# A change to a kernel

A Trainium2 kernel in raw Bass. Each change is traced through the code before it is run; then its result is given, and at the end why.

## The inputs

From the reference program:

~~~python
kernel_name = 'mk_macaron_d1_jaxref_r4_484ca6'
~~~

The reference program's inputs, by name, type and shape:

~~~text
L0_attn_x: float32 [32, 512, 256]
L0_attn_Wq: float32 [256, 256]
L0_attn_Wk: float32 [256, 256]
L0_attn_Wv: float32 [256, 256]
L0_attn_Wf: float32 [256, 256]
L0_attn_g_norm_w: float32 [64]
L0_attn_Wo: float32 [256, 256]
L0_ffn_m1: float32 [256, 64]
L0_ffn_m2: float32 [64, 16, 64]
L0_ffn_mb: float32 [16, 64]
L0_ffn_w1: float32 [256, 16, 64]
L0_ffn_w2: float32 [64, 16, 256]
L0_ffn_b2: float32 [256]
~~~

## The kernel

This version passes the check below. Parts that the changes do not touch are left out, as marked.

~~~python
from contextlib import ExitStack
import concourse.bass as bass
from concourse import mybir
P = 128
class Tile:
    def __init__(self, n0, base, tiles, i=None, unroll=2):
        self.n = n0 if i is None else i * unroll + n0
        self.row = self.n - base
        self.slot = n0 % 2
        self.half = n0 // 2 if i is None else i * (unroll // 2) + n0 // 2
        self.ring = n0 % 4
        self.chunk = (n0 - base) % 4
        self.seq = (n0 - base) // 4 if i is None else i * (unroll // 4) + (n0 - base) // 4
        self.last = base + tiles
    def has(self, lag):
        return not isinstance(self.n, int) or 0 <= self.n - lag < self.last
def after(eng, sem, tile, lag=0):
    if tile.has(lag):
        eng.wait_ge(sem, tile.n + (1 - lag))
def after_dma(eng, sems, tile, lag=0):
    if tile.has(lag):
        eng.wait_ge(sems[tile.slot], tile.half * 16 + 16 * (1 - lag // 2))
def after_ring_dma(eng, sems, tile, lag=0):
    if tile.has(lag):
        eng.wait_ge(sems[tile.ring], tile.seq * 16 + 16 * (1 - lag // 4))
def pipeline(eng, stages, tiles, base, unroll, longest_lag):
    stages = [(*entry, 0)[:3] for entry in stages]
    low = min(o for _, o, _ in stages)
    high = max(o for _, o, _ in stages)
    def step(s, i=None):
        for stage, offset, extra in stages:
            if i is not None or 0 <= s + offset < tiles + extra:
                stage(Tile(base + s + offset, base, tiles, i, unroll))
    start = -(-(longest_lag - low) // unroll) * unroll
    trips = max((tiles - high - start) // unroll, 0)
    for s in range(-high, start):
        step(s)
    if trips:
        with eng.Fori(0, trips) as i:
            for s in range(unroll):
                step(start + s, i)
    for s in range(start + trips * unroll, tiles - low):
        step(s)
def build(nc, a, out, tiles, d_model, d_ff, d2, d_low, heads):
    f32, f16, bf16 = mybir.dt.float32, mybir.dt.float16, mybir.dt.bfloat16
    ALU = mybir.AluOpType
    ACT = mybir.ActivationFunctionType
    AX = mybir.AxisListType
    KD = d_model // P
    KF = d_ff // P
    GROUPS = d_ff // d2
    BANK = 512
    EPS = 1e-5
    S_LOW = 64.0
    S_UP = 64.0
    S_DOWN = 16.0
    FFN_SCALE = 0.5 / (S_UP * S_DOWN)
    FLOOR = -3.0e38
    FAR_BELOW = -(2.0 ** 40)
    S_ATT = 64.0
    HD = d_model // heads
    PAIRS = d_model // P
    CHUNKS = 4
    GATE = 1.0 / 8.0
    QK_SCALE = float(HD) ** -0.5
    MIDDLE = P // 2
    ctx = ExitStack()
    with ctx:
        def sb(name, shape, dt=f32):
            return ctx.enter_context(nc.sbuf_tensor(name, shape, dt))
        def sem(name):
            return ctx.enter_context(nc.semaphore(name))
        def pair(name):
            return [sem(f"{name}0"), sem(f"{name}1")]
        def four(name):
            return [sem(f"{name}{r}") for r in range(4)]
        def psum(scope, name, cols, dt=f32):
            return scope.enter_context(nc.psum_tensor(name, [P, cols], dt))
        ident16 = sb("ident16", [P, P], f16)
        far_ident = sb("far_ident", [P, P], bf16)
        w1_hl = sb("w1_hl", [P, 2, KD, d_ff], f16)
        w2_hl = sb("w2_hl", [P, 2, KF, d_model], f16)
        m1_hl = sb("m1_hl", [P, 2, KD, P], f16)
        m2_high2 = sb("m2_high2", [P, d_ff], f16)
        m2_low_mb = sb("m2_low_mb", [P, d_ff], f16)
        half_b2 = sb("half_b2", [P, d_model])
        restart = sb("restart", [P, d_ff])
        minus_half = sb("minus_half", [P, 1])
        eps_col = sb("eps_col", [P, 1])
        eps_sum_col = sb("eps_sum_col", [P, 1])
        ident32 = sb("ident32", [P, P])
# ... lines 92 to 103 left out
        var_eps = sb("var_eps", [P, 2, 1])
        rstd = sb("rstd", [P, 2, 1])
        xc = sb("xc", [P, 2, d_model])
        xn_hl = sb("xn_hl", [P, 2, 2, d_model], f16)
        xT_hl = sb("xT_hl", [P, 4, 2, KD, P], f16)
        step = sb("step", [P, GROUPS, d2 + 2], bf16)
        low_h1 = sb("low_h1", [P, 2, P], f16)
        names = ["w1", "w2", "m1", "m2", "mb"]
        loaded = {n: sem(f"loaded_{n}") for n in names + ["b2", "wqkfv", "wo", "g"]}
        mb_rows_placed = sem("mb_rows_placed")
        ident_zeroed, ident_made = sem("ident_zeroed"), sem("ident_made")
        far_zeroed = sem("far_zeroed")
        consts_set = sem("consts_set")
        highs_made, lows_made = sem("highs_made"), sem("lows_made")
        mb_chain = sem("mb_chain")
        masks_zeroed, masks_made, wo_scaled = sem("masks_zeroed"), sem("masks_made"), sem("wo_scaled")
        with ExitStack() as staging:
            def st(name, shape, dt=f32):
                return staging.enter_context(nc.sbuf_tensor(name, shape, dt))
            w1_f = st("w1_f", [P, KD, d_ff])
            w2_f = st("w2_f", [P, KF, d_model])
            m1_f = st("m1_f", [P, KD, P])
            m2_f = st("m2_f", [P, d_ff])
            mb_f = st("mb_f", [1, d_ff])
            mb_rest = st("mb_rest", [1, 2, d_ff])
            mb_parts = st("mb_parts", [1, 3, d_ff], f16)
            b2_f = st("b2_f", [P, d_model])
            wqkfv_f = st("wqkfv_f", [P, KD, 4, d_model])
            wo_f = st("wo_f", [P, KD, d_model])
            g_f = st("g_f", [P, 1])
            tri_f = st("tri_f", [P, P])
            half_f = st("half_f", [P, P])
            with nc.Block() as block:
                @block.sync
                def _(sp):
                    sp.dma_start(m1_f[:, :, 0:d_low],
                                 a["m1"].rearrange("(k p) l -> p k l", p=P)).then_inc(loaded["m1"], 16)
                    sp.dma_start(m1_f[:, :, d_low:P],
                                 a["m1"].rearrange("(k p) l -> p k l", p=P)).then_inc(loaded["m1"], 16)
                    for h in range(2):
                        sp.dma_start(m2_f[h * d_low:(h + 1) * d_low, :],
                                     a["m2"].rearrange("l x y -> l (x y)")).then_inc(loaded["m2"], 16)
                    sp.dma_start(mb_f[:, :], a["mb"].rearrange("(a x) y -> a (x y)", a=1)).then_inc(loaded["mb"], 16)
                    sp.dma_start(w1_f[:, :, :],
                                 a["w1"].rearrange("(k p) x y -> p k (x y)", p=P)).then_inc(loaded["w1"], 16)
                    for h in range(2):
                        sp.dma_start(w2_f[h * d2:(h + 1) * d2, :, :],
                                     a["w2"].rearrange("y (c h) d -> h y c d", h=2)[h]).then_inc(loaded["w2"], 16)
                    sp.dma_start(b2_f[:, :], a["b2"].rearrange("(a d) -> a d", a=1).broadcast_to([P, d_model])
                                 ).then_inc(loaded["b2"], 16)
                    for n, w in enumerate(("Wq", "Wk", "Wv", "Wf")):
                        sp.dma_start(wqkfv_f[:, :, n], a[w].rearrange("(k p) d -> p k d", p=P)
                                     ).then_inc(loaded["wqkfv"], 16)
                    sp.dma_start(wo_f[:, :, :], a["Wo"].rearrange("(k p) d -> p k d", p=P)).then_inc(loaded["wo"], 16)
                    for h in range(P // HD):
                        sp.dma_start(g_f[h * HD:(h + 1) * HD, :], a["g"].rearrange("(v a) -> v a", a=1)
                                     ).then_inc(loaded["g"], 16)
                    sp.wait_ge(mb_chain, 5)
                    sp.wait_ge(consts_set, 1)
                    sp.dma_start(m2_low_mb[d_low:d_low + 3, :], mb_parts[0:1, :, :]).then_inc(mb_rows_placed, 16)
                    sp.wait_ge(mb_rows_placed, 16)
                @block.gpsimd
                def _(pool):
                    nc.gpsimd.memset(ident16[:, :], 0.0).then_inc(ident_zeroed, 1)
                    pool.wait_ge(ident_zeroed, 1)
                    nc.gpsimd.affine_select(out=ident16[:, :], in_=ident16[:, :], compare_op=ALU.not_equal,
                                            fill=1.0, base=0, pattern=[[-1, P]],
                                            channel_multiplier=1).then_inc(ident_made, 1)
                    nc.gpsimd.memset(far_ident[:, :], 0.0).then_inc(far_zeroed, 1)
                    pool.wait_ge(far_zeroed, 1)
                    nc.gpsimd.affine_select(out=far_ident[:, :], in_=far_ident[:, :], compare_op=ALU.not_equal,
                                            fill=FAR_BELOW, base=0, pattern=[[-1, P]],
                                            channel_multiplier=1).then_inc(ident_made, 1)
                    nc.gpsimd.memset(minus_half[:, :], -0.5)
                    nc.gpsimd.memset(eps_col[:, :], EPS)
                    nc.gpsimd.memset(eps_sum_col[:, :], EPS * HD)
                    nc.gpsimd.memset(restart[:, :], 0.0).then_inc(ident_zeroed, 1)
                    pool.wait_ge(ident_zeroed, 2)
                    nc.gpsimd.memset(restart[:, 0:d_ff:d2], FLOOR).then_inc(ident_made, 1)
                    nc.gpsimd.memset(ident32[:, :], 0.0).then_inc(masks_zeroed, 1)
                    pool.wait_ge(masks_zeroed, 1)
                    nc.gpsimd.affine_select(out=ident32[:, :], in_=ident32[:, :], compare_op=ALU.not_equal,
                                            fill=1.0, base=0, pattern=[[-1, P]],
                                            channel_multiplier=1).then_inc(masks_made, 1)
                    nc.gpsimd.memset(causal[:, :], 1.0).then_inc(masks_zeroed, 1)
                    pool.wait_ge(masks_zeroed, 2)
                    nc.gpsimd.affine_select(out=causal[:, :], in_=causal[:, :], compare_op=ALU.is_ge,
                                            fill=0.0, base=0, pattern=[[1, P]],
                                            channel_multiplier=-1).then_inc(masks_made, 1)
                    nc.gpsimd.memset(half_f[:, :], 1.0).then_inc(masks_zeroed, 1)
                    pool.wait_ge(masks_zeroed, 3)
                    nc.gpsimd.affine_select(out=half_f[:, :], in_=half_f[:, :], compare_op=ALU.is_ge,
                                            fill=0.0, base=MIDDLE - 1, pattern=[[0, P]],
                                            channel_multiplier=-1).then_inc(masks_made, 1)
                    pool.wait_ge(masks_made, 3)
                    nc.gpsimd.tensor_scalar(early16[:, :], half_f[:, :], GATE, None, ALU.mult)
                    nc.gpsimd.tensor_scalar(late16[:, :], half_f[:, :], -GATE, GATE, ALU.mult, ALU.add)
                    nc.gpsimd.tensor_tensor(tri_f[:, :], causal[:, :], half_f[:, :],
                                            ALU.subtract).then_inc(masks_made, 1)
                    pool.wait_ge(masks_made, 4)
                    nc.gpsimd.tensor_scalar(ramp16[:, :], tri_f[:, :], GATE, None, ALU.mult)
                    nc.gpsimd.memset(own_head[:, :], 0.0).then_inc(masks_zeroed, 1)
                    pool.wait_ge(masks_zeroed, 4)
                    for h in range(P // HD):
                        nc.gpsimd.memset(own_head[h * HD:(h + 1) * HD, h * HD:(h + 1) * HD], 1.0
                                         ).then_inc(masks_made, 1)
                @block.scalar
                def _(act):
                    nc.scalar.preload_act_table_set("natural_log_exp_and_others")
                    act.wait_ge(loaded["m1"], 32)
                    nc.scalar.activation(m1_hl[:, 0], m1_f[:, :, :], ACT.Copy, scale=S_LOW).then_inc(highs_made, 1)
                    act.wait_ge(loaded["m2"], 32)
                    nc.scalar.activation(m2_high2[:, :], m2_f[:, :], ACT.Copy, scale=S_LOW).then_inc(highs_made, 1)
                    act.wait_ge(loaded["w1"], 16)
                    nc.scalar.activation(w1_hl[:, 0], w1_f[:, :, :], ACT.Copy, scale=S_UP).then_inc(highs_made, 1)
                    act.wait_ge(loaded["w2"], 32)
                    nc.scalar.activation(w2_hl[:, 0], w2_f[:, :, :], ACT.Copy, scale=S_DOWN).then_inc(highs_made, 1)
                    act.wait_ge(loaded["b2"], 16)
                    nc.scalar.activation(half_b2[:, :], b2_f[:, :], ACT.Copy, scale=0.5).then_inc(highs_made, 1)
                    act.wait_ge(loaded["wqkfv"], 64)
                    nc.scalar.activation(wqkfv_hl[:, 0], wqkfv_f[:, :, :, :].rearrange("p k n d -> p k (n d)"),
                                         ACT.Copy, scale=S_ATT).then_inc(highs_made, 1)
                    act.wait_ge(wo_scaled, 1)
                    nc.scalar.activation(wo_hl[:, 0], wo_f[:, :, :], ACT.Copy, scale=S_ATT).then_inc(highs_made, 1)
                @block.vector
                def _(dve):
                    nc.vector.memset(step[:, :, :], 0.0)
                    nc.vector.memset(m2_low_mb[d_low:P, :], 0.0).then_inc(consts_set, 1)
                    nc.vector.memset(low_h1[d_low:P, :, :], S_LOW)
                    dve.wait_ge(loaded["mb"], 16)
                    nc.vector.tensor_scalar(mb_parts[:, 0], mb_f[:, :], S_LOW, None, ALU.mult).then_inc(mb_chain, 1)
                    dve.wait_ge(mb_chain, 1)
                    nc.vector.scalar_tensor_tensor(mb_rest[:, 0], mb_f[:, :], S_LOW, mb_parts[:, 0],
                                                   ALU.mult, ALU.subtract).then_inc(mb_chain, 1)
                    dve.wait_ge(mb_chain, 2)
                    nc.vector.tensor_copy(mb_parts[:, 1], mb_rest[:, 0]).then_inc(mb_chain, 1)
                    dve.wait_ge(mb_chain, 3)
                    nc.vector.tensor_sub(mb_rest[:, 1], mb_rest[:, 0], mb_parts[:, 1]).then_inc(mb_chain, 1)
                    dve.wait_ge(mb_chain, 4)
                    nc.vector.tensor_copy(mb_parts[:, 2], mb_rest[:, 1]).then_inc(mb_chain, 1)
                    dve.wait_ge(highs_made, 1)
                    nc.vector.scalar_tensor_tensor(m1_hl[:, 1], m1_f[:, :, :], S_LOW, m1_hl[:, 0],
                                                   ALU.mult, ALU.subtract)
                    dve.wait_ge(highs_made, 2)
                    nc.vector.scalar_tensor_tensor(m2_low_mb[0:d_low, :], m2_f[0:d_low, :], S_LOW,
                                                   m2_high2[0:d_low, :], ALU.mult, ALU.subtract)
                    dve.wait_ge(highs_made, 3)
                    nc.vector.scalar_tensor_tensor(w1_hl[:, 1], w1_f[:, :, :], S_UP, w1_hl[:, 0],
                                                   ALU.mult, ALU.subtract)
                    dve.wait_ge(highs_made, 4)
                    nc.vector.scalar_tensor_tensor(w2_hl[:, 1], w2_f[:, :, :], S_DOWN, w2_hl[:, 0],
                                                   ALU.mult, ALU.subtract)
                    dve.wait_ge(highs_made, 6)
                    nc.vector.scalar_tensor_tensor(wqkfv_hl[:, 1],
                                                   wqkfv_f[:, :, :, :].rearrange("p k n d -> p k (n d)"), S_ATT,
                                                   wqkfv_hl[:, 0], ALU.mult, ALU.subtract)
                    dve.wait_ge(loaded["wo"], 16)
                    dve.wait_ge(loaded["g"], 32)
                    nc.vector.tensor_scalar(wo_f[:, :, :], wo_f[:, :, :], g_f[:, :], None,
                                            ALU.mult).then_inc(wo_scaled, 1)
                    dve.wait_ge(highs_made, 7)
                    nc.vector.scalar_tensor_tensor(wo_hl[:, 1], wo_f[:, :, :], S_ATT, wo_hl[:, 0],
                                                   ALU.mult, ALU.subtract)
        class Norm:
# ... lines 268 to 274 left out
            def load(self, sp, t, src_t):
                after(sp, self.centred, t, lag=2)
                sp.dma_start(x_in[:, t.slot], src_t[t.row]).then_inc(self.loaded[t.slot], 16)
            def stats(self, dve, t):
                after(dve, self.centred, t, lag=2)
                after(dve, self.var_eps_made, t, lag=2)
                after_dma(dve, self.loaded, t)
                nc.vector.bn_stats(stats[:, t.slot], x_in[:, t.slot]).then_inc(self.stats_made, 1)
            def aggregate(self, dve, t):
                if isinstance(t.n, int):
                    after(dve, self.stats_made, t)
                nc.vector.bn_aggr(moments[:, t.slot], stats[:, t.slot]).then_inc(self.moments_made, 1)
            def centre(self, pool, t):
# ... lines 288 to 294 left out
                nc.gpsimd.tensor_tensor(xc[:, t.slot], x_in[:, t.slot],
                                        moments[:, t.slot, 0:1].broadcast_to([P, d_model]), ALU.subtract).then_inc(self.centred, 1)
            def high(self, act, t):
                after(act, self.rstd_made, t)
                after(act, self.centred, t)
                after(act, self.xT_done, t, lag=2)
                nc.scalar.activation(xn_hl[:, t.slot, 0], xc[:, t.slot], ACT.Copy,
                                     scale=rstd[:, t.slot]).then_inc(self.high_made, 1)
            def low(self, dve, t):
                after(dve, self.high_made, t)
                nc.vector.scalar_tensor_tensor(xn_hl[:, t.slot, 1], xc[:, t.slot], rstd[:, t.slot],
                                               xn_hl[:, t.slot, 0], ALU.mult,
                                               ALU.subtract).then_inc(self.low_made, 1)
            def transpose(self, pe, t, xT_ps):
                after(pe, self.low_made, t)
                after(pe, self.xT_made, t, lag=1)
                for part in range(2):
                    for k in range(KD):
                        at = (part * KD + k) * P
                        last = nc.tensor.transpose(xT_ps[:, at:at + P],
                                                   xn_hl[:, t.slot, part, k * P:(k + 1) * P], ident16[:, :])
                last.then_inc(self.xT_done, 1)
            def evacuate(self, act, t, xT_ps):
                after(act, self.xT_done, t)
                nc.scalar.activation(xT_hl[:, t.ring], xT_ps, ACT.Copy).then_inc(self.xT_made, 1)
        def three(dst, left, right, blocks):
            last = None
            for k in range(blocks):
                for lp, rp in ((0, 0), (0, 1), (1, 0)):
                    last = nc.tensor.matmul(dst, left(lp, k), right(rp, k), start=(k == 0 and lp == rp),
                                            stop=(k == blocks - 1 and lp == 1))
            return last
        def ffn_phase(src, dst, base):
            src_t = src.rearrange("(t p) d -> t p d", p=P)
            dst_t = dst.rearrange("(t p) d -> t p d", p=P)
            UNROLL, LONGEST_LAG = 8, 4
            scope = ExitStack()
            def fb(name, shape, dt=f32):
                return scope.enter_context(nc.sbuf_tensor(f"{name}_{base}", shape, dt))
# ... lines 334 to 339 left out
            PER_BANK = BANK // P
# ... lines 341 to 344 left out
            with nc.Block() as block:
                @block.sync
                def _(sp):
                    def load_residual(t):
                        after(sp, out_made, t, lag=2)
                        sp.dma_start(x_res[:, t.slot], src_t[t.row]).then_inc(res_loaded[t.slot], 16)
                    def store(t):
                        after(sp, out_made, t)
                        sp.dma_start(dst_t[t.row], x_out[:, t.slot]).then_inc(out_stored[t.slot], 16)
                    pipeline(sp, [(lambda t: norm.load(sp, t, src_t), 6), (load_residual, 0), (store, -2)],
                             tiles, base, UNROLL, LONGEST_LAG)
                    for s in range(2):
                        sp.wait_ge(out_stored[s], 16 * (base + tiles) // 2)
                @block.gpsimd
                def _(pool):
                    def add_bias(t):
                        after_dma(pool, res_loaded, t)
                        nc.gpsimd.tensor_tensor(x_res[:, t.slot], x_res[:, t.slot], half_b2[:, :],
                                                ALU.add).then_inc(res_biased, 1)
                    pipeline(pool, [(add_bias, -1), (lambda t: norm.centre(pool, t), 5)],
                             tiles, base, UNROLL, LONGEST_LAG)
                @block.scalar
                def _(act):
                    def mid_high(t):
                        after(act, mid_picked, t)
                        after(act, res_done, t, lag=2)
                        nc.scalar.activation(midT_hl[:, t.slot, 0], mid_ps[t.slot][:, :], ACT.Relu
                                             ).then_inc(mid_high_made, 1)
                    def low_high(t):
                        after(act, low_done, t)
                        after(act, logits_done, t, lag=2)
                        nc.scalar.activation(low_hl[:, t.slot], low_ps, ACT.Copy).then_inc(low_high_made, 1)
                        nc.scalar.activation(low_h1[0:d_low, t.slot], low_ps[0:d_low, :],
                                             ACT.Copy).then_inc(low_h1_made, 1)
                    def evacuate_xT(t):
                        after(act, mid_picked, t, lag=4)
                        norm.evacuate(act, t, xT_ps)
                    pipeline(act, [(lambda t: norm.high(act, t), 4), (low_high, 2), (mid_high, 0),
                                   (evacuate_xT, 3)],
                             tiles, base, UNROLL, LONGEST_LAG)
                @block.vector
                def _(dve):
                    groups = runmax[:, :].rearrange("p (g d) -> p g d", g=GROUPS)
                    def first_max(t):
                        after(dve, logits_done, t)
                        nc.vector.tensor_tensor_scan(runmax[:, :], restart[:, :], logits_ps[:, :], FLOOR,
                                                     ALU.add, ALU.max).then_inc(runmax_made, 1)
                    def reached(t):
                        after(dve, runmax_made, t)
                        nc.vector.tensor_tensor(step[:, :, 1:d2 + 1], groups,
                                                groups[:, :, d2 - 1:d2].broadcast_to([P, GROUPS, d2]),
                                                ALU.is_equal).then_inc(step_made, 1)
                    def reject(t):
                        after(dve, step_made, t)
                        after(dve, mid_picked, t, lag=2)
                        nc.vector.tensor_tensor(
                            unpicked[:, t.slot].rearrange("p (g d) -> p g d", g=GROUPS),
                            step[:, :, 0:d2], step[:, :, 1:d2 + 1],
                            ALU.is_ge).then_inc(unpicked_made, 1)
                    def mid_low(t):
                        after(dve, mid_high_made, t)
                        nc.vector.scalar_tensor_tensor(midT_hl[:, t.slot, 1], mid_ps[t.slot][:, :], 0.0,
                                                       midT_hl[:, t.slot, 0], ALU.max,
                                                       ALU.subtract).then_inc(mid_low_made, 1)
                    def low_low(t):
                        after(dve, low_high_made, t)
                        nc.vector.tensor_tensor(low_hl[d_low:P, t.slot], low_ps[d_low:P, :],
                                                low_hl[d_low:P, t.slot], ALU.subtract).then_inc(low_low_made, 1)
                    def finish(t):
                        after(dve, res_done, t)
                        after(dve, res_biased, t)
                        after_dma(dve, out_stored, t, lag=2)
                        nc.vector.scalar_tensor_tensor(x_out[:, t.slot],
                                                       res_ps[:, 0:d_model], FFN_SCALE,
                                                       x_res[:, t.slot], ALU.mult, ALU.add).then_inc(out_made, 1)
                    pipeline(dve, [(finish, -2), (lambda t: norm.stats(dve, t), 5), (low_low, 2),
                                   (first_max, 1), (reached, 1),
                                   (lambda t: norm.aggregate(dve, t), 5), (lambda t: norm.low(dve, t), 4),
                                   (reject, 1), (mid_low, 0)],
                             tiles, base, UNROLL, LONGEST_LAG)
                @block.tensor
                def _(pe):
                    def mask_logits(t):
                        after(pe, low_low_made, t)
                        after(pe, low_h1_made, t)
                        after(pe, runmax_made, t, lag=1)
                        for c in range(2):
                            cols = slice(c * BANK, (c + 1) * BANK)
                            nc.tensor.matmul(logits_ps[:, cols], low_hl[:, t.slot], m2_high2[:, cols],
                                             start=True, stop=False)
                            last = nc.tensor.matmul(logits_ps[:, cols], low_h1[:, t.slot], m2_low_mb[:, cols],
                                                    start=False, stop=True)
                        last.then_inc(logits_done, 1)
                    def up(t):
                        after(pe, mid_low_made, t, lag=2)
                        for c in range(KF):
                            cols = slice(c * P, (c + 1) * P)
                            for k in range(KD):
                                for wp, xp in ((0, 0), (0, 1), (1, 0)):
                                    nc.tensor.matmul(mid_ps[t.slot][:, cols], w1_hl[:, wp, k, cols],
                                                     xT_hl[:, t.ring, xp, k],
                                                     start=(c % PER_BANK == 0 and k == 0 and wp == xp),
                                                     stop=False, skip_group_check=True)
                    def pick(t):
                        after(pe, unpicked_made, t)
                        for c in range(KF):
                            cols = slice(c * P, (c + 1) * P)
                            last = nc.tensor.matmul(mid_ps[t.slot][:, cols], unpicked[:, t.slot, cols],
                                                    far_ident[:, :], start=False, stop=True,
                                                    skip_group_check=True)
                        last.then_inc(mid_picked, 1)
                    def low_rank(t):
                        after(pe, norm.xT_made, t)
                        after(pe, low_low_made, t, lag=1)
                        after(pe, low_h1_made, t, lag=1)
                        three(low_ps, lambda p, k: m1_hl[:, p, k], lambda p, k: xT_hl[:, t.ring, p, k],
                              KD).then_inc(low_done, 1)
                    def down(t):
                        after(pe, mid_low_made, t)
                        after(pe, out_made, t, lag=1)
                        three(res_ps[:, 0:d_model],
                              lambda p, k: midT_hl[:, t.slot, p, k], lambda p, k: w2_hl[:, p, k],
                              KF).then_inc(res_done, 1)
                    def transpose_x(t):
                        after(pe, low_h1_made, t, lag=1)
                        after(pe, low_low_made, t, lag=1)
                        norm.transpose(pe, t, xT_ps)
                    pipeline(pe, [(mask_logits, 1), (low_rank, 2), (up, 0), (pick, 0), (transpose_x, 3),
                                  (down, -1)],
                             tiles, base, UNROLL, LONGEST_LAG)
            scope.close()
        def project_phase(src, projected):
            src_t = src.rearrange("(t p) d -> t p d", p=P)
            base, UNROLL, LONGEST_LAG = 0, 4, 4
            D = d_model
# ... lines 480 to 484 left out
            qkfv_out = scope.enter_context(nc.sbuf_tensor("qkfv_out", [P, 4, 4, D], f32))
# ... lines 486 to 489 left out
            with nc.Block() as block:
                @block.sync
                def _(sp):
                    def store(t):
                        after(sp, swish_made, t)
                        after(sp, fv_scaled, t)
                        sp.dma_start(projected[t.row], qkfv_out[:, t.ring]).then_inc(qkfv_stored[t.ring], 16)
                    pipeline(sp, [(lambda t: norm.load(sp, t, src_t), 6), (store, 0)],
                             tiles, base, UNROLL, LONGEST_LAG)
                    for r in range(4):
                        sp.wait_ge(qkfv_stored[r], 16 * tiles // 4)
                @block.gpsimd
                def _(pool):
                    pipeline(pool, [(lambda t: norm.centre(pool, t), 5)], tiles, base, UNROLL, LONGEST_LAG)
                @block.vector
                def _(dve):
                    def low(t):
                        after(dve, norm.stats_made, t, lag=-1)
                        norm.low(dve, t)
                    pipeline(dve, [(lambda t: norm.stats(dve, t), 5), (low, 4),
                                   (lambda t: norm.aggregate(dve, t), 5)],
                             tiles, base, UNROLL, LONGEST_LAG)
                @block.scalar
                def _(act):
                    nc.scalar.preload_act_table_set("silu_and_others")
                    def evacuate_xT(t):
                        after(act, fv_projected, t, lag=4)
                        norm.evacuate(act, t, xT_ps[t.slot])
                    def swish(t):
                        after(act, qk_projected, t)
                        after_ring_dma(act, qkfv_stored, t, lag=4)
                        nc.scalar.activation(qkfv_out[:, t.ring, 0:2],
                                             bank_qk[t.slot][:, :].rearrange("p (n d) -> p n d", n=2),
                                             ACT.Silu, scale=1.0 / S_ATT).then_inc(swish_made, 1)
                    def scale_fv(t):
                        after(act, fv_projected, t)
                        nc.scalar.activation(qkfv_out[:, t.ring, 2:4],
                                             bank_fv[t.slot][:, :].rearrange("p (n d) -> p n d", n=2),
                                             ACT.Copy, scale=1.0 / S_ATT).then_inc(fv_scaled, 1)
                    pipeline(act, [(lambda t: norm.high(act, t), 4), (evacuate_xT, 2), (swish, 0), (scale_fv, 0)],
                             tiles, base, UNROLL, LONGEST_LAG)
                @block.tensor
                def _(pe):
                    def transpose_x(t):
                        norm.transpose(pe, t, xT_ps[t.slot])
                    def project_qk(t):
                        after(pe, norm.xT_made, t)
                        after(pe, swish_made, t, lag=2)
                        for a in range(PAIRS):
                            cols = slice(a * P, (a + 1) * P)
                            three(bank_qk[t.slot][:, cols], lambda p, k: wqkfv_hl[:, p, k, cols],
                                  lambda p, k: xT_hl[:, t.ring, p, k], KD)
                        three(bank_qk[t.slot][:, D:2 * D], lambda p, k: xT_hl[:, t.ring, p, k],
                              lambda p, k: wqkfv_hl[:, p, k, D:2 * D], KD).then_inc(qk_projected, 1)
                    def project_fv(t):
                        after(pe, fv_scaled, t, lag=2)
                        three(bank_fv[t.slot][:, :], lambda p, k: xT_hl[:, t.ring, p, k],
                              lambda p, k: wqkfv_hl[:, p, k, 2 * D:4 * D], KD).then_inc(fv_projected, 1)
                    pipeline(pe, [(project_qk, 0), (transpose_x, 3), (project_fv, 0)],
                             tiles, base, UNROLL, LONGEST_LAG)
            scope.close()
        def attention_phase(src, projected, dst):
# ... lines 552 to 554 left out
            D = d_model
            scope = ExitStack()
            def fb(name, shape, dt=f32):
                return scope.enter_context(nc.sbuf_tensor(name, shape, dt))
# ... lines 559 to 603 left out
            S = {n: sem(n) for n in (
# ... lines 605 to 613 left out
            def heads_of(ap):
                return ap.rearrange("p (h m) -> p h m", h=heads)
            def pairs_of(ap):
                return ap.rearrange("p (a c) -> p a c", a=PAIRS)
            def per_head(ap):
                return ap.rearrange("p (h a) -> p h a", a=1).broadcast_to([P, heads, HD])
            LATER = range(1, CHUNKS)
            EARLIER = range(0, CHUNKS - 1)
            def after_chunk(eng, sem, t, counted, lag=0):
                chunk = (t.chunk - lag) % CHUNKS
                if chunk in counted and t.has(lag):
                    seq = t.seq + (t.chunk - lag) // CHUNKS
                    eng.wait_ge(sem, seq * len(counted) + chunk - counted[0] + 1)
            def after_last_chunk(eng, sem, t, counted, lag):
                if (t.chunk - lag) % CHUNKS not in counted:
                    lag += 1
                after_chunk(eng, sem, t, counted, lag)
            with nc.Block() as block:
                @block.sync
                def _(sp):
                    def load_gate(t):
                        after(sp, S["gate_logsig"], t, lag=4)
                        sp.dma_start(gate[:, t.ring], projected[t.row, :, 3]).then_inc(gate_loaded[t.ring], 16)
                    def load_qkv(t):
                        after(sp, S["o_done"], t, lag=4)
                        sp.dma_start(qkv[:, t.ring], projected[t.row, :, 0:3]).then_inc(qkv_loaded[t.ring], 16)
                    def load_residual(t):
                        after(sp, S["att_res_added"], t, lag=2)
                        sp.dma_start(x_res[:, t.slot], src_t[t.row]).then_inc(res_loaded[t.slot], 16)
                    def store(t):
                        after(sp, S["att_res_added"], t)
                        sp.dma_start(dst_t[t.row], x_out[:, t.slot]).then_inc(out_stored[t.slot], 16)
                    pipeline(sp, [(load_residual, -3), (load_qkv, 2), (load_gate, 6), (store, -4)],
                             tiles, base, UNROLL, LONGEST_LAG)
                    for s in range(2):
                        sp.wait_ge(out_stored[s], 16 * tiles // 2)
                @block.gpsimd
                def _(pool):
                    def gate_low(t):
                        after(pool, S["gate_high"], t)
                        nc.gpsimd.tensor_tensor(gate_hl[:, t.ring, 1], logsig[:, t.slot], gate_hl[:, t.ring, 0],
                                                ALU.subtract).then_inc(S["gate_low"], 1)
                    def own_decay(t):
                        if t.chunk:
                            after_chunk(pool, S["decay_rows_made"], t, LATER)
                            after_chunk(pool, S["Hk_made"], t, LATER, lag=4)
                            nc.gpsimd.tensor_tensor(
                                pairs_of(decay_own[:, t.ring]), pairs_of(decay_rows[:, t.ring]),
                                own_head[:, :].rearrange("p (a c) -> p a c", a=1).broadcast_to([P, PAIRS, P]),
                                ALU.mult).then_inc(S["decay_own_made"], 1)
                    def weight(t):
                        after(pool, S["prob_made"], t)
                        after(pool, S["PtT_done"], t, lag=2)
                        nc.gpsimd.tensor_tensor(Pt[:, t.slot], prob[:, t.slot], expG[:, t.ring],
                                                ALU.mult).then_inc(S["Pt_made"], 1)
                    def rms(t):
                        after(pool, S["o_sum_made"], t)
                        nc.gpsimd.tensor_tensor(o_sum_eps[:, t.slot], o_sum[:, t.slot],
                                                eps_sum_col[:, :].broadcast_to([P, heads]),
                                                ALU.add).then_inc(S["o_sum_eps_made"], 1)
                        after(pool, S["o_sum_eps_made"], t)
                        nc.gpsimd.tensor_tensor(o_rms[:, t.slot], o_sum_eps[:, t.slot],
                                                minus_half[:, :].broadcast_to([P, heads]),
                                                ALU.pow).then_inc(S["o_rms_made"], 1)
                        after(pool, S["o_rms_made"], t)
                        after(pool, S["o_low_made"], t, lag=2)
                        nc.gpsimd.tensor_tensor(heads_of(o_norm[:, t.slot]), heads_of(o_raw[:, t.slot]),
                                                per_head(o_rms[:, t.slot]), ALU.mult).then_inc(S["o_norm_made"], 1)
                    pipeline(pool, [(rms, -2), (weight, 0), (gate_low, 4), (own_decay, 2)],
                             tiles, base, UNROLL, LONGEST_LAG)
# ... lines 684 to 686 left out
                    def gate_abs(t):
                        after_ring_dma(act, gate_loaded, t)
                        nc.scalar.activation(absgate[:, t.slot], gate[:, t.ring], ACT.Abs
                                             ).then_inc(S["gate_abs"], 1)
# ... lines 691 to 738 left out
                    def evacuate_PtT(t):
                        after(act, S["PtT_done"], t)
                        after(act, S["o_done"], t, lag=2)
                        nc.scalar.activation(PtT[:, t.slot], pairs_of(PtT_ps), ACT.Copy).then_inc(S["PtT_made"], 1)
                    def square(t):
                        after(act, S["o_raw_made"], t)
                        after(act, S["o_sum_made"], t, lag=2)
                        nc.scalar.activation(o_sq[:, t.slot], o_raw[:, t.slot], ACT.Square
                                             ).then_inc(S["o_sq_made"], 1)
# ... lines 748 to 752 left out
                    def evacuate_oT(t):
                        after(act, S["oT_done"], t)
                        after(act, S["proj_done"], t, lag=2)
                        nc.scalar.activation(oT[:, t.slot], oT_ps, ACT.Copy).then_inc(S["oT_made"], 1)
# ... lines 757 to 799 left out
                    def invert_totals(t):
                        after(dve, S["prob_made"], t)
                        nc.vector.reciprocal(inv_total[:, t.slot], total[:, t.slot]
                                             ).then_inc(S["inv_total_made"], 1)
# ... lines 804 to 840 left out
                    def sum_squares(t):
                        after(dve, S["o_sq_made"], t)
                        nc.vector.tensor_reduce(o_sum[:, t.slot], heads_of(o_sq[:, t.slot]), AX.X, ALU.add
                                                ).then_inc(S["o_sum_made"], 1)
                    def o_low(t):
                        after(dve, S["o_high_made"], t)
                        nc.vector.tensor_tensor(o_hl[:, t.slot, 1], o_norm[:, t.slot], o_hl[:, t.slot, 0],
                                                ALU.subtract).then_inc(S["o_low_made"], 1)
                    def finish(t):
                        after(dve, S["proj_done"], t)
                        after_dma(dve, res_loaded, t)
                        after_dma(dve, out_stored, t, lag=2)
                        nc.vector.scalar_tensor_tensor(x_out[:, t.slot], out_ps, HD ** 0.5 / S_ATT,
                                                       x_res[:, t.slot], ALU.mult, ALU.add
                                                       ).then_inc(S["att_res_added"], 1)
# ... lines 856 to 974 left out
                                  (read_out, -1), (transpose_Pt, 0)],
                             tiles, base, UNROLL, LONGEST_LAG)
            scope.close()
        norm = Norm("ffn")
        res_loaded, out_stored = pair("res_loaded"), pair("out_stored")
        low_done, low_high_made = sem("low_done"), sem("low_high_made")
        low_h1_made, low_low_made = sem("low_h1_made"), sem("low_low_made")
        logits_done, runmax_made, step_made = sem("logits_done"), sem("runmax_made"), sem("step_made")
        unpicked_made, mid_picked = sem("unpicked_made"), sem("mid_picked")
        mid_high_made, mid_low_made = sem("mid_high_made"), sem("mid_low_made")
        res_done, res_biased, out_made = sem("res_done"), sem("res_biased"), sem("out_made")
        x1 = nc.dram_tensor("x1", [tiles * P, d_model], f32, kind="Internal").ap()
        x2 = nc.dram_tensor("x2", [tiles * P, d_model], f32, kind="Internal").ap()
        ffn_phase(a["x"], x1, 0)
        projected = nc.dram_tensor("projected", [tiles, P, 4, d_model], f32, kind="Internal").ap()
# ... lines 990 to 992 left out
INPUTS = {
# ... lines 994 to 997 left out
def kernel(**inputs):
# ... lines 999 to 1004 left out
    for short, name in INPUTS.items():
# ... lines 1006 to 1010 left out
        a[short] = nc.dram_tensor(f"in_{name}", arr.shape, _mybir.dt.from_np(arr.dtype), kind="ExternalInput").ap()
    tokens, d_model = arrays["in_L0_attn_x"].shape
    d_low, groups, d2 = arrays["in_L0_ffn_m2"].shape
    heads = d_model // arrays["in_L0_attn_g_norm_w"].shape[0]
    out = nc.dram_tensor("out", (tokens, d_model), _mybir.dt.float32, kind="ExternalOutput").ap()
# ... lines 1016 to 1019 left out
~~~

## The check

Each version is built for the chip and then run in the instruction-level simulator with its race detector on. The run must end, and the outputs must be finite and agree with the reference within bounds. A version can fail by a data race, a semaphore race, a deadlock, NaN or inf, wrong values, a read of memory that it has not written, or a refusal by the build. The simulator fills memory that was never written with NaN and refuses most reads of bytes that still belong to an earlier tile. The race detector takes semaphore waits and drains, with what follows from them, as order. Queue order serves between TensorE's matmuls and transposes, except in the row-tile case below; on another engine it does not order a compute instruction's write after an earlier compute instruction's read, whatever the distance. It also counts as data races, when nothing orders them, two engines on one PSUM bank and 32-partition quadrant, reads included; two matmuls from different row tiles of one tiling mode into one bank and quadrant; and two Pool instructions in which different Q7 cores both read or both write the same 16 partitions, the cores being counted from each operand's start partition. A wait on an engine's compute instruction covers its earlier compute instructions. Most reads of SBUF or PSUM bytes last written under another tensor's name are refused, padding included.

## Change 1, to the kernel above

~~~diff
--- before.py
+++ after.py
@@ -82,7 +82,8 @@
         w2_hl = sb("w2_hl", [P, 2, KF, d_model], f16)
         m1_hl = sb("m1_hl", [P, 2, KD, P], f16)
         m2_high2 = sb("m2_high2", [P, d_ff], f16)
-        m2_low_mb = sb("m2_low_mb", [P, d_ff], f16)
+        m2_low2 = sb("m2_low2", [P, d_ff], f16)
+        mb_rows = sb("mb_rows", [P, d_ff])
         half_b2 = sb("half_b2", [P, d_model])
         restart = sb("restart", [P, d_ff])
         minus_half = sb("minus_half", [P, 1])
@@ -107,15 +108,12 @@
         xn_hl = sb("xn_hl", [P, 2, 2, d_model], f16)
         xT_hl = sb("xT_hl", [P, 4, 2, KD, P], f16)
         step = sb("step", [P, GROUPS, d2 + 2], bf16)
-        low_h1 = sb("low_h1", [P, 2, P], f16)
+        low_h2 = sb("low_h2", [P, 2, P], f16)
         names = ["w1", "w2", "m1", "m2", "mb"]
         loaded = {n: sem(f"loaded_{n}") for n in names + ["b2", "wqkfv", "wo", "g"]}
-        mb_rows_placed = sem("mb_rows_placed")
         ident_zeroed, ident_made = sem("ident_zeroed"), sem("ident_made")
         far_zeroed = sem("far_zeroed")
-        consts_set = sem("consts_set")
         highs_made, lows_made = sem("highs_made"), sem("lows_made")
-        mb_chain = sem("mb_chain")
         masks_zeroed, masks_made, wo_scaled = sem("masks_zeroed"), sem("masks_made"), sem("wo_scaled")
         with ExitStack() as staging:
             def st(name, shape, dt=f32):
@@ -124,9 +122,6 @@
             w2_f = st("w2_f", [P, KF, d_model])
             m1_f = st("m1_f", [P, KD, P])
             m2_f = st("m2_f", [P, d_ff])
-            mb_f = st("mb_f", [1, d_ff])
-            mb_rest = st("mb_rest", [1, 2, d_ff])
-            mb_parts = st("mb_parts", [1, 3, d_ff], f16)
             b2_f = st("b2_f", [P, d_model])
             wqkfv_f = st("wqkfv_f", [P, KD, 4, d_model])
             wo_f = st("wo_f", [P, KD, d_model])
@@ -143,7 +138,8 @@
                     for h in range(2):
                         sp.dma_start(m2_f[h * d_low:(h + 1) * d_low, :],
                                      a["m2"].rearrange("l x y -> l (x y)")).then_inc(loaded["m2"], 16)
-                    sp.dma_start(mb_f[:, :], a["mb"].rearrange("(a x) y -> a (x y)", a=1)).then_inc(loaded["mb"], 16)
+                    sp.dma_start(mb_rows[:, :], a["mb"].rearrange("(a x) y -> a (x y)", a=1).broadcast_to([P, d_ff])
+                                 ).then_inc(loaded["mb"], 16)
                     sp.dma_start(w1_f[:, :, :],
                                  a["w1"].rearrange("(k p) x y -> p k (x y)", p=P)).then_inc(loaded["w1"], 16)
                     for h in range(2):
@@ -158,10 +154,6 @@
                     for h in range(P // HD):
                         sp.dma_start(g_f[h * HD:(h + 1) * HD, :], a["g"].rearrange("(v a) -> v a", a=1)
                                      ).then_inc(loaded["g"], 16)
-                    sp.wait_ge(mb_chain, 5)
-                    sp.wait_ge(consts_set, 1)
-                    sp.dma_start(m2_low_mb[d_low:d_low + 3, :], mb_parts[0:1, :, :]).then_inc(mb_rows_placed, 16)
-                    sp.wait_ge(mb_rows_placed, 16)
                 @block.gpsimd
                 def _(pool):
                     nc.gpsimd.memset(ident16[:, :], 0.0).then_inc(ident_zeroed, 1)
@@ -228,25 +220,14 @@
                 @block.vector
                 def _(dve):
                     nc.vector.memset(step[:, :, :], 0.0)
-                    nc.vector.memset(m2_low_mb[d_low:P, :], 0.0).then_inc(consts_set, 1)
-                    nc.vector.memset(low_h1[d_low:P, :, :], S_LOW)
                     dve.wait_ge(loaded["mb"], 16)
-                    nc.vector.tensor_scalar(mb_parts[:, 0], mb_f[:, :], S_LOW, None, ALU.mult).then_inc(mb_chain, 1)
-                    dve.wait_ge(mb_chain, 1)
-                    nc.vector.scalar_tensor_tensor(mb_rest[:, 0], mb_f[:, :], S_LOW, mb_parts[:, 0],
-                                                   ALU.mult, ALU.subtract).then_inc(mb_chain, 1)
-                    dve.wait_ge(mb_chain, 2)
-                    nc.vector.tensor_copy(mb_parts[:, 1], mb_rest[:, 0]).then_inc(mb_chain, 1)
-                    dve.wait_ge(mb_chain, 3)
-                    nc.vector.tensor_sub(mb_rest[:, 1], mb_rest[:, 0], mb_parts[:, 1]).then_inc(mb_chain, 1)
-                    dve.wait_ge(mb_chain, 4)
-                    nc.vector.tensor_copy(mb_parts[:, 2], mb_rest[:, 1]).then_inc(mb_chain, 1)
+                    nc.vector.tensor_scalar(mb_rows[:, :], mb_rows[:, :], S_LOW * S_LOW, None, ALU.mult)
                     dve.wait_ge(highs_made, 1)
                     nc.vector.scalar_tensor_tensor(m1_hl[:, 1], m1_f[:, :, :], S_LOW, m1_hl[:, 0],
                                                    ALU.mult, ALU.subtract)
                     dve.wait_ge(highs_made, 2)
-                    nc.vector.scalar_tensor_tensor(m2_low_mb[0:d_low, :], m2_f[0:d_low, :], S_LOW,
-                                                   m2_high2[0:d_low, :], ALU.mult, ALU.subtract)
+                    nc.vector.scalar_tensor_tensor(m2_low2[:, :], m2_f[:, :], S_LOW, m2_high2[:, :],
+                                                   ALU.mult, ALU.subtract)
                     dve.wait_ge(highs_made, 3)
                     nc.vector.scalar_tensor_tensor(w1_hl[:, 1], w1_f[:, :, :], S_UP, w1_hl[:, 0],
                                                    ALU.mult, ALU.subtract)
@@ -365,22 +346,25 @@
                              tiles, base, UNROLL, LONGEST_LAG)
                 @block.scalar
                 def _(act):
+                    act.wait_ge(logits_opened, 1 if base == 0 else 2)
                     def mid_high(t):
                         after(act, mid_picked, t)
                         after(act, res_done, t, lag=2)
                         nc.scalar.activation(midT_hl[:, t.slot, 0], mid_ps[t.slot][:, :], ACT.Relu
                                              ).then_inc(mid_high_made, 1)
+                    def seed_logits(t):
+                        after(act, runmax_made, t, lag=1)
+                        nc.scalar.activation(logits_ps[:, :], mb_rows[:, :], ACT.Copy).then_inc(logits_seeded, 1)
                     def low_high(t):
                         after(act, low_done, t)
                         after(act, logits_done, t, lag=2)
                         nc.scalar.activation(low_hl[:, t.slot], low_ps, ACT.Copy).then_inc(low_high_made, 1)
-                        nc.scalar.activation(low_h1[0:d_low, t.slot], low_ps[0:d_low, :],
-                                             ACT.Copy).then_inc(low_h1_made, 1)
+                        nc.scalar.activation(low_h2[:, t.slot], low_ps, ACT.Copy).then_inc(low_h2_made, 1)
                     def evacuate_xT(t):
                         after(act, mid_picked, t, lag=4)
                         norm.evacuate(act, t, xT_ps)
                     pipeline(act, [(lambda t: norm.high(act, t), 4), (low_high, 2), (mid_high, 0),
-                                   (evacuate_xT, 3)],
+                                   (evacuate_xT, 3), (seed_logits, 2)],
                              tiles, base, UNROLL, LONGEST_LAG)
                 @block.vector
                 def _(dve):
@@ -408,6 +392,7 @@
                                                        ALU.subtract).then_inc(mid_low_made, 1)
                     def low_low(t):
                         after(dve, low_high_made, t)
+                        after(dve, low_h2_made, t)
                         nc.vector.tensor_tensor(low_hl[d_low:P, t.slot], low_ps[d_low:P, :],
                                                 low_hl[d_low:P, t.slot], ALU.subtract).then_inc(low_low_made, 1)
                     def finish(t):
@@ -424,16 +409,23 @@
                              tiles, base, UNROLL, LONGEST_LAG)
                 @block.tensor
                 def _(pe):
+                    for c in range(2):
+                        last = nc.tensor.matmul(logits_ps[:, c * BANK:(c + 1) * BANK], m2_high2[:, 0:P],
+                                                m2_high2[:, 0:BANK], start=True, stop=True)
+                    last.then_inc(logits_opened, 1)
                     def mask_logits(t):
                         after(pe, low_low_made, t)
-                        after(pe, low_h1_made, t)
-                        after(pe, runmax_made, t, lag=1)
+                        after(pe, low_h2_made, t)
+                        after(pe, logits_seeded, t)
                         for c in range(2):
                             cols = slice(c * BANK, (c + 1) * BANK)
                             nc.tensor.matmul(logits_ps[:, cols], low_hl[:, t.slot], m2_high2[:, cols],
-                                             start=True, stop=False)
-                            last = nc.tensor.matmul(logits_ps[:, cols], low_h1[:, t.slot], m2_low_mb[:, cols],
-                                                    start=False, stop=True)
+                                             start=False, stop=False, skip_group_check=True)
+                        for c in range(2):
+                            cols = slice(c * BANK, (c + 1) * BANK)
+                            rows = slice(c * d_low, (c + 1) * d_low)
+                            last = nc.tensor.matmul(logits_ps[:, cols], low_h2[rows, t.slot], m2_low2[rows, cols],
+                                                    start=False, stop=True, skip_group_check=True)
                         last.then_inc(logits_done, 1)
                     def up(t):
                         after(pe, mid_low_made, t, lag=2)
@@ -456,7 +448,7 @@
                     def low_rank(t):
                         after(pe, norm.xT_made, t)
                         after(pe, low_low_made, t, lag=1)
-                        after(pe, low_h1_made, t, lag=1)
+                        after(pe, low_h2_made, t, lag=1)
                         three(low_ps, lambda p, k: m1_hl[:, p, k], lambda p, k: xT_hl[:, t.ring, p, k],
                               KD).then_inc(low_done, 1)
                     def down(t):
@@ -466,10 +458,10 @@
                               lambda p, k: midT_hl[:, t.slot, p, k], lambda p, k: w2_hl[:, p, k],
                               KF).then_inc(res_done, 1)
                     def transpose_x(t):
-                        after(pe, low_h1_made, t, lag=1)
+                        after(pe, low_h2_made, t, lag=1)
                         after(pe, low_low_made, t, lag=1)
                         norm.transpose(pe, t, xT_ps)
-                    pipeline(pe, [(mask_logits, 1), (low_rank, 2), (up, 0), (pick, 0), (transpose_x, 3),
+                    pipeline(pe, [(low_rank, 2), (mask_logits, 1), (up, 0), (pick, 0), (transpose_x, 3),
                                   (down, -1)],
                              tiles, base, UNROLL, LONGEST_LAG)
             scope.close()
@@ -978,7 +970,8 @@
         norm = Norm("ffn")
         res_loaded, out_stored = pair("res_loaded"), pair("out_stored")
         low_done, low_high_made = sem("low_done"), sem("low_high_made")
-        low_h1_made, low_low_made = sem("low_h1_made"), sem("low_low_made")
+        low_h2_made, low_low_made = sem("low_h2_made"), sem("low_low_made")
+        logits_opened, logits_seeded = sem("logits_opened"), sem("logits_seeded")
         logits_done, runmax_made, step_made = sem("logits_done"), sem("runmax_made"), sem("step_made")
         unpicked_made, mid_picked = sem("unpicked_made"), sem("mid_picked")
         mid_high_made, mid_low_made = sem("mid_high_made"), sem("mid_low_made")
~~~

### Trace

1. The diff, hunk by hunk.
- SBUF: `m2_low_mb` becomes `m2_low2` [128, d_ff] f16. `mb_rows` [128, d_ff] f32 is new.
- `low_h1` becomes `low_h2`. Semaphores `mb_rows_placed`, `consts_set`, `mb_chain` go.
- Staging tensors `mb_f`, `mb_rest`, `mb_parts` go.
- The `mb` DMA broadcasts into `mb_rows`, `loaded["mb"]` +16.
- SP's tail waits and row-placing DMA go.
- Vector setup: two memsets and the `mb` chain go; `mb_rows` is scaled in place by 4096.
- `m2_low2` is written on 128 partitions.
- ScalarE waits on `logits_opened`; `seed_logits` (offset 2) writes `logits_ps`; `low_h2` takes the whole of `low_ps`.
- `low_low` also waits on `low_h2_made`.
- TensorE: two opener matmuls. `mask_logits` has `start=False` throughout, waits on `logits_seeded`, and ends in two 64-row matmuls.
- Renamed waits in `low_rank` and `transpose_x`; `low_rank` now precedes `mask_logits`.
- New semaphores `low_h2_made`, `logits_opened`, `logits_seeded`.

2. Setup. Two loads of `d_low` rows fill 128 partitions, so `d_low` = 64; two banks give d_ff = 1024. `mb_rows` is written by the DMA and scaled after `dve.wait_ge(loaded["mb"], 16)`. Its first ScalarE read lies in a later block. `step` and `m1_hl[:, 1]` also cross that boundary without an increment, so the block end is the order relied on. `m2_low2` waits on `highs_made` 2, which follows `loaded["m2"]` 32, so both halves of `m2_f` are written. The removed waits guarded only removed tensors. `low_h2[:, slot]` is written whole by `low_high` before `mask_logits` reads it. Growth is 4 KiB per partition; the allocations are partly left out, so no total is formed.

3. Values. Does the seed survive? The Trainium skill, "PSUM — Partial Sum Buffer", states that ScalarE writes leave the written-bits alone, and that a matmul without `first_mm` adds where the bit is set and overwrites where it is clear. Each opener has `start=True` and writes 128 partitions by 512 columns, so every bit of both banks is set. No later printed matmul into `logits_ps` has `start=True`, and 1024 f32 columns fill the two banks. The seed is therefore added to. The old bias was 64 times the parts of 64·mb, which is 4096·mb, equal to the new seed. For c = 0 the low term uses rows 0:64 of `low_h2` and `m2_low2`; for c = 1 rows 64:128. `m1_f` and `m2_f` hold the same data in both halves, so both give high(low) times low(m2). The sums match.

4. `logits_opened`. The first phase brings it to 1. The second `ffn_phase` call is left out; with base = tiles the wait is for 2, met only by that phase's opener. The increment sits on the second matmul and covers the first. The first seed follows both openers.

5. `logits_ps` per tile. `seed_logits(0)`: `has(1)` is false, so only step 4's wait applies. `seed_logits(1)` waits `runmax_made` ≥ 1, the Vector read of tile 0, which itself waited `logits_done` ≥ 1. `mask_logits(n)` waits `logits_seeded` ≥ n+1, so the dropped `runmax_made` wait is covered through the seed. Each phase adds `tiles` increments, so n+1 holds at n = base. `seed_logits(base)` waits `runmax_made` ≥ base, already met. The three engines take turns on these banks.

6. Is there a cycle? In step s ScalarE issues high(s+4), low_high(s+2), mid_high(s), evacuate_xT(s+3), seed(s+2). TensorE issues low_rank(s+2), mask_logits(s+1), up(s), pick(s), transpose_x(s+3), down(s−1). Vector issues low_low(s+2) before first_max(s+1) and reject(s+1).
- seed(s+2) needs first_max(s+1), Vector step s.
- That needs mask_logits(s+1) and, by queue, low_low(s+2).
- low_low(s+2) needs low_high(s+2), earlier on ScalarE than the seed, which needs low_rank(s+2), first on TensorE.
- mask_logits(s+1) needs seed(s+1), low_low(s+1), low_high(s+1), all step s−1.
- low_rank(s+2) needs evacuate_xT(s+2) and low_low(s+1), step s−1.
- mid_high(s) needs pick(s), which needs reject(s), step s−1.
- evacuate_xT(s+3) needs transpose_x(s+3), which needs low_low(s+2) and low(s+3); both come without the seed of step s.
At s = −2: low_rank(0), low_high(0), transpose_x(1), evacuate_xT(1), seed(0) all proceed. At s = −1: low_rank(1), mask_logits(0), first_max(0), seed(1). At s = tiles−2 only mask_logits(tiles−1) and first_max(tiles−1) of this group remain, their seed issued a step earlier. Nothing waits in a ring.

7. `low_ps`. The new wait in `low_low` keeps the Vector read after ScalarE's second read, now on all four quadrants. low_rank(n) waits for both reads of tile n−1. `low_high(n)` overwrites slot n%2 after `logits_done` ≥ n−1, which covers the read by mask_logits(n−2).

8. Does the earlier `low_rank` collide in a shared bank? The allocation of `low_ps` and `xT_ps` is left out. The waits in `transpose_x` on the readers of `low_ps` are printed. low_rank(n) waits `xT_made` ≥ n+1, the ScalarE read of `xT_ps`. evacuate_xT(n+1) follows transpose_x(n+1), which follows low_low(n). down(s−2) precedes low_rank(s+2) on the queue, and finish(s−2) in Vector step s reads `res_ps`. Formerly mask_logits(s+1) preceded low_rank(s+2), but its waits reached only Vector step s−1, so finish(s−2) was unordered with low_rank then too. The swap removes `runmax_made` ≥ s+1 and the step s−1 waits ahead of low_rank; what remains is low_low(s+1). Between that and first_max(s) Vector issues nothing, and first_max reads only the logits banks. No order on another bank is lost.

9. Row tiles. The last two matmuls use rows 0:64 and rows 64:128, different row tiles of one mode. Do they meet in a bank? c = 0 writes columns 0:512, c = 1 writes 512:1024, so different banks. Each bank's other writer is the full 128-row matmul, a different tiling mode, issued earlier on the queue. Across tiles, bank 0 always gets rows 0:64 and bank 1 rows 64:128. The increment is on the c = 1 matmul only; the check lets a wait on an instruction cover the engine's earlier ones, and the Trainium skill, "TensorE: Matmul & The Clock Gate", states that matmuls finish in program order. `lhsT` and `rhs` share the start partition, 0 or 64, as that page requires.

10. Legality. The seed is an f32 ScalarE write of 1024 columns from SBUF to PSUM, a 4-byte dtype and under the 4K limit. The openers read `m2_high2`, written in setup; their finite output is overwritten by the seed. In the second phase the PSUM allocation is left out; the openers write both banks whole before any accumulation. In `low_low` only one input is in SBUF.

11. Weighing. No printed line gives a certain fault. The riskiest new accesses are the accumulation onto the seed, closed by the `start=True` openers and `after(pe, logits_seeded, t)`, and the half-row matmuls, kept apart by `cols = slice(c * BANK, (c + 1) * BANK)`. A possible fault remains in how the race detector orders the full-row and half-row matmuls in one bank, and in the unseen PSUM layout. The version is expected to pass.

Verdict before the run: it passes the check (chance of passing: 77 in 100).

### Result

The version passed the check. It also gave the right result on a Trainium2 chip.

## Why change 1 passed

A near version failed with a data race:

~~~text
PsumBankConflict: PSUM bank conflict (core 0): DVE READ(front_ps_0) and the earlier Activation READ(front_ps_0) both use PSUM bank 6, partitions 64-95, and nothing orders them: the earlier instruction is Activation instruction #13 and engine DVE is only synchronized with Activation instructions through #12.
Prior Instruction I-679 : ACT Activation out=[dt.float16@low_h2_set:[[256, 128], [1, 128]]] in=[dt.float32@front_ps_0_set+256:[[512, 128], [1, 128]], 0, 1, 0] func=ActivationFunctionType.Copy  update:S[low_h2_made]++1
[cut]
~~~

From that version to this one:

~~~diff
--- before.py
+++ after.py
@@ -393,4 +393,5 @@
                     def low_low(t):
                         after(dve, low_high_made, t)
+                        after(dve, low_h2_made, t)
                         nc.vector.tensor_tensor(low_hl[d_low:P, t.slot], low_ps[d_low:P, :],
                                                 low_hl[d_low:P, t.slot], ALU.subtract).then_inc(low_low_made, 1)
~~~

The change holds at the shared read of `low_ps`. `low_high` now reads all 128 partitions twice on ScalarE, into `low_hl` (`low_high_made`) and then into `low_h2` (`low_h2_made`). `low_low` reads `low_ps[d_low:P, :]` on VectorE.

The rule is in the check and in the Trainium skill, "PSUM — Partial Sum Buffer": two engines may not access one bank and 32-partition quadrant at once, reads against reads included. The page measured the collision error and wrong data for a ScalarE read against a VectorE read.

The near version waited only on `low_high_made`. Its message shows VectorE synchronized through Activation instruction #12, while #13, I-679, the copy into `low_h2` that updates `low_h2_made`, reads bank 6, partitions 64-95. The VectorE instruction is cut from the message; it is likely `low_low`. `after(dve, low_h2_made, t)` orders it after that copy. Message and page agree.

In the original kernel the same `low_low` needed no such wait: the second copy read `low_ps[0:d_low, :]`, partitions 0-63, other quadrants than 64-127.

The seed survives because the `start=True` openers set the written-bits of both logits banks and `mask_logits` uses `start=False` after `logits_seeded`.

The trace in hindsight. Step 7 decided it: it tied the new wait in `low_low` to ScalarE's second read, now on all four quadrants, the pair the near version's message shows. Step 3 closed the seeding. The closing step ranked this read below other risks.

Step 8 is right in "Between that and first_max(s) Vector issues nothing". low_low(s+1) is in Vector step s−1, and first_max(s) follows it directly in that step, so the sentence holds on recount.

Steps 2, 4, 8 and 10 rested on left-out lines: the space total, the second phase's base, the PSUM layout. The result settles those and the doubt on full-row against half-row matmuls in one bank.

To carry over. When a change widens the partition range of a ScalarE or VectorE read of PSUM, list the other engines that touch the same bank and quadrants, readers included. Check that their wait covers the last such instruction and not only an earlier one on that engine.
